# A change to a kernel

A Trainium2 kernel in raw Bass. Each change is traced through the code before it is run; then its result is given, and at the end why.

## The inputs

From the reference program:

~~~python
kernel_name = 'mk_adaln_ffn_d1_seqx_r4_1ecc4f'
~~~

The reference program's inputs, by name, type and shape:

~~~text
x: float32 [8, 256, 1024]
itok_B_2_6: int32 [8]
L0_cond_W_gate: float32 [2752, 1024]
L0_cond_W_up: float32 [2752, 1024]
L0_cond_W_down: float32 [1024, 2752]
L0_cond_A_gate: float32 [1, 16, 16, 1024]
L0_cond_B_gate: float32 [1, 16, 2752, 16]
L0_cond_A_up: float32 [1, 16, 16, 1024]
L0_cond_B_up: float32 [1, 16, 2752, 16]
L0_cond_A_down: float32 [1, 16, 16, 2752]
L0_cond_B_down: float32 [1, 16, 1024, 16]
L0_ffn_W_gate: float32 [1024, 8]
L0_ffn_b_gate: float32 [8]
L0_ffn_W_e: float32 [8, 1024, 1024]
L0_ffn_b_e: float32 [8, 1024]
~~~

## The kernel

This version passes the check below. Parts that the changes do not touch are left out, as marked.

~~~python
from contextlib import ExitStack
import concourse.bass as bass
from concourse import mybir
F32 = mybir.dt.float32
F32R = mybir.dt.float32r
BF16 = mybir.dt.bfloat16
I32 = mybir.dt.int32
U32 = mybir.dt.uint32
ALU = mybir.AluOpType
ACT = mybir.ActivationFunctionType
AX = mybir.AxisListType
T = 2048
H = 1024
F = 2752
NG = 4
NC = 22
# ... lines 17 to 24 stand in the diff
         (0, 6): S2 + 17, (0, 7): S2 + 18, (1, 0): S2 + 19, (1, 1): S2 + 20, (1, 2): S2 + 21}
class Jobs:
    def __init__(self):
        self.jobs = []
    def add(self, key, fn, *args):
        self.jobs.append((key, len(self.jobs), fn, args))
    def run(self, eng):
        for _, _, fn, args in sorted(self.jobs, key=lambda j: j[:2]):
# ... lines 33 to 37 left out
def unit_down(g, h, j):
    return g * NU + S2 + 11 * h + j
# ... lines 40 to 54 left out
def build(nc, xp, xn, wp, agu, bgu, bdn, itok, wgt, wgb, bg, we, be, cst_f, cst_i, ident_d, ut_d, out):
    pieces = piece_list()
    at = {p: i for i, p in enumerate(pieces)}
    LT = [(12 + t, h, t % 2) for h in range(2) for t in range(4)]
    LT_AT = {(q, h): m for m, (q, h, _) in enumerate(LT)}
    NP = len(pieces)
    ctx = ExitStack()
    with ctx:
        def sb(name, shape, dt):
            return ctx.enter_context(nc.sbuf_tensor(name, shape, dt))
        def sem(name):
            return ctx.enter_context(nc.semaphore(name))
# ... lines 67 to 70 left out
        RN = LO + 2 * LA
        R = sb("R", [128, RN], F32R)
        ring = sb("ring", [128, RW * 2048], F32R)
        TT = sb("TT", [96, 3, 512], F32R)
        raw = sb("raw", [128, RW, 1024], F32)
        AB = sb("AB", [128, 2240], F32)
        braw = AB[0:96, 0:1024].rearrange("p (a n) -> p a n", a=2)
        araw = AB[:, 1024:2240].rearrange("p (a n) -> p a n", a=2)
        ybuf = sb("ybuf", [128, 4, 1024], F32)
        sbuf2 = sb("sbuf2", [128, 4, 512], F32)
        ytp = sb("ytp", [128, 1024], F32)
        ident = sb("ident", [128, 128], F32)
        ut = sb("ut", [128, 256], BF16)
        cf = sb("cf", [128, 352], F32)
        ci = sb("ci", [128, 32], F32)
        wg_s = sb("wg_s", [128, 8, 8], F32)
        bg_s = sb("bg_s", [128, 8], F32)
        Lp = sb("Lp", [128, 2, 4, 8], F32)
        Lg = sb("Lg", [128, 16, 8], F32)
        mx = sb("mx", [128, 16, 8], F32)
        mi = sb("mi", [128, 16, 8], U32)
        lorai = sb("lorai", [128, 8], I32)
        loraf = sb("loraf", [128, 8], F32)
# ... lines 94 to 102 stand in the diff
        PS = ctx.enter_context(nc.psum_tensor("PS", [128, 8, 512], F32))
        def x_t(part, k):
            return R[:, XO + part * 4096 + k * 512: XO + part * 4096 + (k + 1) * 512]
        def act_t(c, part):
            o = AO + c * 1024 + part * 512
            return R[:, o:o + 512]
        def b_t(slot):
            return R[0:96, BO + slot * 512: BO + (slot + 1) * 512]
        def a_t(b):
            return R[:, LO + b * LA: LO + (b + 1) * LA]
        def ring_t(n, part):
            o = (n % RW) * 2048 + part * 1024
            return ring[:, o:o + 1024]
# ... lines 116 to 118 left out
        s_w0, s_w0h, s_w0l = sem("s_w0"), sem("s_w0h"), sem("s_w0l")
        s_c = sem("s_c")
        s_cb = sem("s_cb")
        s_init = sem("s_init")
        s_idx = sem("s_idx")
        s_raw = [sem(f"s_raw{i}") for i in range(RW)]
        s_hi, s_lo = sem("s_hi"), sem("s_lo")
        s_pe = sem("s_pe")
        s_silu, s_a, s_ah = sem("s_silu"), sem("s_a"), sem("s_ah")
        s_act, s_u21 = sem("s_act"), sem("s_u21")
        s_braw = [sem("s_braw0"), sem("s_braw1")]
        s_bh, s_bl = sem("s_bh"), sem("s_bl")
        s_ar, s_lh, s_ll = sem("s_ar"), sem("s_lh"), sem("s_ll")
# ... lines 132 to 138 stand in the diff
        s_x0 = sem("s_x0")
# ... lines 140 to 145 stand in the diff
        s_bias, s_zc, s_ba = sem("s_bias"), sem("s_zc"), sem("s_ba")
        s_gd = [sem(f"s_gd{i}") for i in range(3)]
        s_tp, s_tc, s_tlo = sem("s_tp"), sem("s_tc"), sem("s_tlo")
        s_blk, s_zr, s_sc = sem("s_blk"), sem("s_zr"), sem("s_sc")
# ... lines 150 to 159 stand in the diff
        block = ctx.enter_context(nc.Block())
        def logit_unit(o):
            return 2 * (o // 3)
        @block.sync
        def _(sp):
            def load(i):
                kind, a, b = pieces[i]
                if i >= RW:
                    sp.wait_ge(s_lo, i - RW + 1)
                if kind == "x":
                    src = xp[a * 4 + b]
                elif kind == "w":
                    src = wp[b]
                else:
                    src = we[a, b]
                sp.dma_start(raw[:, i % RW, :], src).then_inc(s_raw[i % RW], 16)
# ... lines 176 to 179 left out
                return "w", g + 1, logit_unit(4 * (s - 2) + 3) + 7
            def load_wb(n):
                if n >= 2:
                    sp.wait_ge(s_lm, 4 * (n - 1))
                sp.dma_start(ytp[:, (n % 2) * 512:(n % 2) * 512 + 512],
# ... lines 185 to 195 stand in the diff
                             be[ex].partition_broadcast(128)).then_inc(s_bias, 16)
            sp.dma_start(raw[:, 0, 0:512], wp[0][:, 0:512]).then_inc(s_w0, 16)
            load(1)
            sp.dma_start(raw[:, 0, 512:1024], wp[0][:, 512:1024]).then_inc(s_raw[0], 16)
            sp.dma_start(lorai[:, :], itok.partition_broadcast(128)).then_inc(s_c, 16)
            sp.dma_start(ci[:, :], cst_i).then_inc(s_c, 16)
            load(2)
            for dst, src in ((ident[:, :], ident_d), (ut[:, :], ut_d), (cf[:, :], cst_f), (wg_s[:, :, :], wgt),
                             (bg_s[:, :], bg.partition_broadcast(128))):
                sp.dma_start(dst, src).then_inc(s_cb, 16)
# ... lines 206 to 217 left out
        def ioa(ap):
            return bass.IndirectOffsetOnAxis(ap=ap, axis=0)
        def gather_a(e, g):
            if g == 0:
                e.wait_ge(s_idx, 3)
            else:
                e.wait_ge(s_ll, 2 * g)
            for b in range(2):
                e.indirect_dma_start(out=araw[:, b, :], out_offset=None, in_=agu,
                                     in_offset=ioa(idx_a[:, 2 * g + b:2 * g + b + 1])).then_inc(s_ar, 16)
        def gather_b(e, g, i):
# ... lines 229 to 231 left out
            if i < NC:
                for b in range(2):
                    e.indirect_dma_start(out=braw[:, n % 2, b * 256:(b + 1) * 256], out_offset=None, in_=bgu,
                                         in_offset=ioa(idx_b[0:96, 2 * g + b, i:i + 1])).then_inc(s_braw[n % 2], 16)
            else:
                h, b = divmod(i - NC, 2)
                e.indirect_dma_start(out=braw[:, n % 2, :], out_offset=None, in_=bdn,
                                     in_offset=ioa(idx_d[0:96, 2 * g + b, h:h + 1])).then_inc(s_braw[n % 2], 16)
        def braw_value(n):
            return 16 * sum(2 if m % 26 < NC else 1 for m in range(n % 2, n + 1, 2))
        def b_use(g, i):
            if i < NC:
                return unit_up(g, i)
            return unit_down(g, (i - NC) // 2, 10)
        def store_y(e, g, h, t0, t1):
            e.wait_ge(s_ya, 4 * g + 2 * h + (t1 + 1) // 2)
# ... lines 248 to 254 stand in the diff
                e.dma_start(out[T:T + 128, :], xn[0:128, :]).then_inc(s_x0, 16)
        for g in range(NG):
            pool.add(g * NU - 30, gather_a, g)
            for i in range(26):
                n = g * 26 + i
                p2 = n - 2
                pool.add(b_use(p2 // 26, p2 % 26) - 6 if n >= 2 else -20, gather_b, g, i)
            pool.add(g * NU + 10, lambda e, g=g: (e.wait_ge(s_pe, g * NU + 6), copy_x(e, g)))
            pool.add(g * NU + NU - 11, store_y, g, 0, 0, 4)
            if g < NG - 1:
                pool.add(g * NU + NU - 0.5, store_y, g, 1, 0, 4)
# ... lines 266 to 302 stand in the diff
        act = Jobs()
        dve = Jobs()
        def arrived(e, i):
            e.wait_ge(s_raw[i % RW], 16 * (i // RW + 1))
        def piece_dst(i, part):
# ... lines 308 to 317 left out
        def split_hi(e, i):
            kind, a, b = pieces[i]
            if i == 0:
                e.wait_ge(s_w0, 16)
                e.activation(ring_t(0, 0)[:, 0:512], raw[:, 0, 0:512], ACT.Copy).then_inc(s_w0h, 1)
                return
            if i == 1:
                arrived(e, 1)
                e.activation(piece_dst(1, 0), raw[:, 1, :], ACT.Copy).then_inc(s_w0h, 1)
                arrived(e, 0)
                e.activation(ring_t(0, 0)[:, 512:1024], raw[:, 0, 512:1024], ACT.Copy).then_inc(s_hi, 2)
# ... lines 329 to 338 left out
            e.activation(piece_dst(i, 0), raw[:, i % RW, :], ACT.Copy).then_inc(s_hi, 1)
        def split_lo(e, i):
            if i == 0:
                e.wait_ge(s_w0h, 1)
                e.tensor_tensor(ring_t(0, 1)[:, 0:512], raw[:, 0, 0:512], ring_t(0, 0)[:, 0:512],
                                ALU.subtract).then_inc(s_w0l, 1)
                return
            if i == 1:
                e.wait_ge(s_w0h, 2)
                e.tensor_tensor(piece_dst(1, 1), raw[:, 1, :], piece_dst(1, 0), ALU.subtract).then_inc(s_w0l, 1)
                e.wait_ge(s_hi, 2)
                e.tensor_tensor(ring_t(0, 1)[:, 512:1024], raw[:, 0, 512:1024], ring_t(0, 0)[:, 512:1024],
                                ALU.subtract).then_inc(s_lo, 2)
                return
            e.wait_ge(s_hi, i + 1)
            e.tensor_tensor(piece_dst(i, 1), raw[:, i % RW, :], piece_dst(i, 0), ALU.subtract).then_inc(s_lo, 1)
# ... lines 355 to 367 left out
        def a_hi(e, g):
            e.wait_ge(s_ar, 32 * (g + 1))
            e.wait_ge(s_init, 1)
            e.wait_ge(s_ba, 1)
            if g:
                e.wait_ge(s_pe, unit_down(g - 1, 0, 1) + 1)
            for b in range(2):
                e.activation(grp(a_t(b), 0), araw[:, b, :].rearrange("p (q m) -> p q m", m=16),
                             ACT.Copy).then_inc(s_lh, 1)
        def a_lo(e, g):
            for b in range(2):
                e.wait_ge(s_lh, 2 * g + b + 1)
                e.tensor_tensor(grp(a_t(b), 16), araw[:, b, :].rearrange("p (q m) -> p q m", m=16),
                                grp(a_t(b), 0), ALU.subtract).then_inc(s_ll, 1)
        def b_hi(e, n):
# ... lines 383 to 385 left out
            e.activation(b_t(n % 2), braw[:, n % 2, :], ACT.Copy).then_inc(s_bh, 1)
        def b_lo(e, n):
            e.wait_ge(s_bh, n + 1)
            m = b_t(n % 2)[32:64, :]
            e.tensor_tensor(m, braw[32:64, n % 2, :], m, ALU.subtract).then_inc(s_bl, 1)
# ... lines 391 to 396 left out
        def t_lo(e, g):
            e.wait_ge(s_th, 6 * g + 4)
            for q in range(2):
                e.scalar_tensor_tensor(out=TT[64:96, q, :], in0=PS[32 * q:32 * q + 32, 2, :], scalar=0.5,
                                       in1=TT[0:32, q, :], op0=ALU.mult, op1=ALU.subtract).then_inc(s_tl, 1)
        def td_hi(e, g):
            e.wait_ge(s_t, 2 * g + 2)
            for r in range(2):
                e.activation(TT[32 * r:32 * r + 32, 2, :], PS[0:32, 4, :], ACT.Copy, scale=0.5).then_inc(s_th, 1)
        def td_lo(e, g):
            e.wait_ge(s_th, 6 * g + 6)
            e.scalar_tensor_tensor(out=TT[64:96, 2, :], in0=PS[0:32, 4, :], scalar=0.5, in1=TT[0:32, 2, :],
                                   op0=ALU.mult, op1=ALU.subtract).then_inc(s_tl, 1)
        def silu(e, g, c):
# ... lines 411 to 414 left out
            bank = 2 * (c % 2)
            if c < NC - 1:
                e.activation(sbuf2[:, c % 2, :], PS[:, bank, :], ACT.Silu).then_inc(s_silu, 1)
            else:
                e.wait_ge(s_act, n)
                e.activation(sbuf2[0:64, c % 2, :], PS[0:64, bank, :], ACT.Silu).then_inc(s_silu, 1)
                e.activation(sbuf2[0:64, 2, :], PS[64:128, bank, :], ACT.Copy).then_inc(s_u21, 1)
        def gated(e, g, c):
            n = g * NC + c
            e.wait_ge(s_silu, n + 1)
            if n >= 2:
                e.wait_ge(s_act, n - 1)
            if c < NC - 1:
                e.wait_ge(s_pe, unit_up(g, c) + 1)
                e.tensor_tensor(sbuf2[:, 2 + c % 2, :], sbuf2[:, c % 2, :], PS[:, 2 * (c % 2) + 1, :],
                                ALU.mult).then_inc(s_a, 1)
            else:
                e.wait_ge(s_u21, g + 1)
                e.tensor_tensor(sbuf2[0:64, 2 + c % 2, :], sbuf2[0:64, c % 2, :], sbuf2[0:64, 2, :],
                                ALU.mult).then_inc(s_a, 1)
        def act_hi(e, g, c):
# ... lines 436 to 438 left out
            e.activation(act_t(c, 0)[0:p, :], sbuf2[0:p, 2 + c % 2, :], ACT.Copy).then_inc(s_ah, 1)
        def act_lo(e, g, c):
# ... lines 441 to 446 left out
            e.tensor_tensor(dst, sbuf2[0:p, 2 + c % 2, :], act_t(c, 0)[0:p, :], ALU.subtract).then_inc(s_act, 1)
        def y_out(e, g, h, tt, s):
            if tt < 3:
                e.wait_ge(s_z, g * 6 + h * 3 + tt + 1)
            else:
                e.wait_ge(s_pe, unit_down(g, h, 10) + 1)
            if g and h == 0:
                e.wait_ge(s_yst, 32 * g)
                e.wait_ge(s_lm, 64 * g)
            dst = ybuf[:, tt, h * 512:(h + 1) * 512]
            if s is s_ya:
                e.activation(dst, PS[:, 4 * h + tt, :], ACT.Copy).then_inc(s, 1)
            else:
                e.tensor_copy(dst, PS[:, 4 * h + tt, :]).then_inc(s, 1)
        def lt_copy(e, m):
            q, h, slot = LT[m]
            e.wait_ge(s_lt, m + 1)
            if m >= 2:
                e.wait_ge(s_lg, m - 1)
            e.activation(ytp[:, slot * 512:(slot + 1) * 512], PS[:, slot, :], ACT.Copy).then_inc(s_lc, 1)
# ... lines 467 to 475 left out
        def choice(e, g):
            e.wait_ge(s_L, 4 * (g + 1) if g < NG - 1 else 18)
            ts = slice(4 * g, 4 * g + 4)
            ids = mi[:, ts, 0:2].rearrange("p t (s o) -> p s t o", o=1)
            e.tensor_tensor(oh[:, :, ts, :], io8.rearrange("p (a b e) -> p a b e", a=1, b=1).to_broadcast([128, 2, 4, 8]),
                            ids.to_broadcast([128, 2, 4, 8]), ALU.is_equal).then_inc(s_oe, 1)
            e.wait_ge(s_oe, g + 1)
            e.tensor_tensor(msk[:, ts, :], oh[:, 0, ts, :], oh[:, 1, ts, :], ALU.add).then_inc(s_m, 1)
        def l_step(e, g, o):
# ... lines 485 to 494 left out
            e.tensor_tensor_reduce(out=PS[:, 5 + n % 3, :], in0=ybuf[:, tt, h * 512:(h + 1) * 512],
                                   in1=ytp[:, (s % 2) * 512:(s % 2) * 512 + 512], scale=1.0, scalar=0.0,
                                   op0=ALU.mult, op1=ALU.add, accum_out=Lp[:, h, tt, x:x + 1]).then_inc(s_lm, 1)
# ... lines 498 to 542 left out
        for q in range(12, 16):
            act.add(unit_down(NG - 1, 1, q - 11) + 0.06, lt_copy, LT_AT[q, 0])
            act.add(unit_down(NG - 1, 1, 10) + 0.2, lt_copy, LT_AT[q, 1])
            if q % 2:
                dve.add(unit_down(NG - 1, 1, 10) + 0.3, l_add, q - 1)
# ... lines 548 to 558 stand in the diff
                e.wait_ge(s_blk, b)
            tp = PS[:, 2 * (b % 2):2 * (b % 2) + 2, :].rearrange("p a n -> p (a n)")
            e.wait_ge(s_tlo, b)
            e.activation(ytp[:, :], tp, ACT.Copy)
            e.activation(ring_t(b % 2, 0), tp, ACT.Copy).then_inc(s_tc, 1)
        def blk_out(e, b):
            e.wait_ge(s_blk, b + 2)
            if b >= 2:
                e.wait_ge(s_sc, 16 * (b - 1))
            z = PS[:, 4 + 2 * (b % 2):6 + 2 * (b % 2), :]
            y = sbuf2[:, 2 * (b % 2):2 * (b % 2) + 2, :]
            e.activation(y, z, ACT.Copy).then_inc(s_zc, 1)
            e.wait_ge(s_ba, b + 2)
# ... lines 572 to 578 stand in the diff
            elif b < NB:
                with e.If(used > b):
                    fn(*args)
        @block.gpsimd
        def _(e):
            e.memset(R[:, LO:LO + LA].bitcast(F32), 0.0).then_inc(s_init, 1)
# ... lines 585 to 609 stand in the diff
                n[0] += 1
                ins.then_inc(s_v, 1)
                e.wait_ge(s_v, n[0])
            return link
        def adapter_rows(e):
            link = linker(e, 0)
            e.wait_ge(s_c, 32)
            link(e.tensor_copy(loraf[:, :], lorai[:, :]))
            link(e.scalar_tensor_tensor(out=idx_a[:, :], in0=loraf[:, :], scalar=128.0,
                                        in1=ci[:, 24:25].to_broadcast([128, 8]), op0=ALU.mult, op1=ALU.add))
            l3 = loraf[:, :].rearrange("p (b o) -> p b o", o=1)
            link(e.scalar_tensor_tensor(out=idx_b[:, :, :], in0=l3.to_broadcast([128, 8, NC]), scalar=352.0,
                                        in1=cB.rearrange("p (o c) -> p o c", o=1).to_broadcast([128, 8, NC]),
                                        op0=ALU.mult, op1=ALU.add))
            e.scalar_tensor_tensor(out=idx_d[:, :, :], in0=l3.to_broadcast([128, 8, 2]), scalar=32.0,
# ... lines 625 to 643 stand in the diff
                                 tri.rearrange("p (e j) -> p e j", j=8), ALU.mult))
            link(e.tensor_reduce(RT[:, 392:408], cmp2, AX.X, ALU.add))
# ... lines 646 to 651 stand in the diff
            with nc.allow_low_precision(reason="whole numbers under 2^13"):
                link(e.tensor_reduce(posi[:, 0, :].rearrange("p (s t) -> p s t", s=2), at_row, AX.X, ALU.add))
# ... lines 654 to 694 stand in the diff
                    i = at[("e", ex, k)]
                    arrived(e, i)
                    link(e.tensor_copy(s_w_t(ex, k, 0), raw[:, i % RW, :]))
                    e.tensor_tensor(s_w_t(ex, k, 1), raw[:, i % RW, :], s_w_t(ex, k, 0), ALU.subtract).then_inc(s_lo, 1)
        @block.tensor
        def _(e):
            def mm3(out_, hi, lo, whi, wlo, start, stop=False):
# ... lines 702 to 704 left out
            def lora_in(g):
                e.wait_ge(s_ll, 2 * g + 2)
# ... lines 707 to 722 left out
            def first(g, c, q):
                n = g * NU + 2 * c + q
                bank = 2 * (c % 2) + q
                m0 = g * NC + c
                e.wait_ge(*((s_w0l, 1) if n == 0 else (s_lo, at[("w", g, 2 * c + q)] + 1)))
# ... lines 728 to 738 left out
                for k in range(8):
# ... lines 740 to 742 left out
                    elif c == 0 and q == 0 and k % 2 == 0:
                        e.wait_ge(s_lo, at[("x", g, k // 2)] + 1)
# ... lines 745 to 747 left out
                if c == NC - 1:
                    lora_out(g, c, bank, 0, False)
                    lora_out(g, c, bank, 1, True).then_inc(s_pe, 1)
# ... lines 751 to 756 left out
                else:
                    lora_out(g, c, bank, q, True).then_inc(s_pe, 1)
            def lora_down_in(g, c):
                e.wait_ge(s_act, g * NC + c + 1)
                if c == 0 and g:
                    e.wait_ge(s_ya, 4 * g)
                for part in range(2 if c < NC - 1 else 1):
                    for b in range(2):
                        m = e.matmul(PS[:, 4, b * 256:(b + 1) * 256], a_t(b)[:, (16 + c) * 32:(16 + c) * 32 + 128],
                                     act_t(c, part)[:, b * 256:(b + 1) * 256],
                                     start=(c == 0 and part == 0 and b == 0), stop=(c == NC - 1),
                                     skip_group_check=True)
                if c == NC - 1:
                    m.then_inc(s_t, 1)
            def down(g, h, j):
                n = unit_down(g, h, j)
                e.wait_ge(s_lo, at[("w", g, n - g * NU)] + 1)
                e.wait_ge(s_act, g * NC + 2 * j + 2 if h == 0 else g * NC + NC)
                if j == 0 and h == 0:
                    e.wait_ge(s_a, g * NC + NC - 1)
                if j == 0 and h == 1:
# ... lines 778 to 783 stand in the diff
                    o = PS[:, 4 * h + tt, :]
                    ts = slice(tt * 128, (tt + 1) * 128)
                    whi, wlo = (x[:, cc * 512:(cc + 1) * 512] for x in w)
                    if c < NC - 1:
                        return mm3(o, act_t(c, 0)[:, ts], act_t(c, 1)[:, ts], whi, wlo, start=(c == 0))
# ... lines 789 to 799 left out
                e.wait_ge(s_bl, g * 26 + NC + 2 * h + 2)
# ... lines 801 to 811 left out
            def logit_turn(m):
# ... lines 813 to 822 left out
                i.then_inc(s_lt, 1)
            def logit_sum(m):
# ... lines 825 to 827 left out
                for k in range(4):
                    i = e.matmul(PS[:, 2 + (q - 12) // 2, col:col + 8],
                                 ytp[:, slot * 512 + k * 128:slot * 512 + (k + 1) * 128], wg_s[:, 4 * h + k, :],
                                 start=(k == 0 and h == 0 and q % 2 == 0), stop=(k == 3 and h == 1),
                                 skip_group_check=True)
                i.then_inc(s_lg, 1)
            for g in range(NG):
                for c in range(NC):
                    first(g, c, 0)
                    if c < NC - 1:
                        first(g, c, 1)
                    if c:
                        lora_down_in(g, c - 1)
                for h in range(2):
                    for j in range(11):
# ... lines 843 to 848 stand in the diff
                            if 2 <= j <= 5:
                                logit_sum(LT_AT[10 + j, 0])
            last = [LT_AT[12 + t, 1] for t in range(4)]
            logit_turn(last[2])
            logit_sum(last[1])
# ... lines 854 to 900 stand in the diff
                    e.wait_ge(s_tc, b + 1)
                    e.wait_ge(s_tlo, b + 1)
                e.wait_ge(s_lo, ready)
                if b >= 2:
                    e.wait_ge(s_zc, b - 1)
                def products(ks):
                    for k in ks:
                        kk = slice(k * 128, (k + 1) * 128)
# ... lines 909 to 915 stand in the diff
                if b < 31:
                    turn(b + 1)
# ... lines 918 to 924 stand in the diff
def tables():
    import numpy as np
    p = np.arange(128)
# ... lines 928 to 934 stand in the diff
    cf[:, 144:208] = (e[None, :] < e[:, None]).reshape(-1)
    cf[:, 208:336] = np.arange(128)
    cf[:, 336] = 2049 + p
    ci = np.zeros((128, 32), np.float32)
    ci[:, 0:22] = ((p % 16) * 22)[:, None] + np.arange(22)
    ci[:, 22:24] = ((p % 16) * 2)[:, None] + np.arange(2)
    ci[:, 24] = p
    ut = np.concatenate([(p[:, None] < p[None, :]), np.ones((128, 128), bool)], 1)
    return cf, ci, np.eye(128, dtype=np.float32), ut
def kernel(**inputs):
# ... lines 945 to 967 left out
    bgt, but, bdt = (A["L0_cond_B_" + n][0].transpose(0, 2, 1) for n in ("gate", "up", "down"))
    z = np.zeros((16, 16, 64), np.float32)
    bgt = np.concatenate([bgt, z], 2).reshape(16, 16, 22, 1, 128)
    but = np.concatenate([but[:, :, :2688], z, but[:, :, 2688:]], 2).reshape(16, 16, 22, 1, 128)
# ... lines 972 to 976 left out
    cf, ci, ident, ut = tables()
# ... lines 978 to 990 left out
~~~

## The check

Each version is built for the chip and then run in the instruction-level simulator with its race detector on. The run must end, and the outputs must be finite and agree with the reference within bounds. A version can fail by a data race, a semaphore race, a deadlock, NaN or inf, wrong values, a read of memory that it has not written, or a refusal by the build. The simulator fills memory that was never written with NaN and refuses most reads of bytes that still belong to an earlier tile. The race detector takes semaphore waits and drains, with what follows from them, as order. Queue order serves between TensorE's matmuls and transposes, except in the row-tile case below; on another engine it does not order a compute instruction's write after an earlier compute instruction's read, whatever the distance. It also counts as data races, when nothing orders them, two engines on one PSUM bank and 32-partition quadrant, reads included; two matmuls from different row tiles of one tiling mode into one bank and quadrant; and two Pool instructions in which different Q7 cores both read or both write the same 16 partitions, the cores being counted from each operand's start partition. A wait on an engine's compute instruction covers its earlier compute instructions. Most reads of SBUF or PSUM bytes last written under another tensor's name are refused, padding included.

## Change 1, to the kernel above

~~~diff
--- before.py
+++ after.py
@@ -17,8 +17,8 @@
 NU = 65
 S2 = 43
 NE = 8
-NB = 39
-NBP = 40
+ET = 12
+NB = 41
 RW = 3
 XAT = [S2 + 4, S2 + 7, S2 + 10, S2 + 13]
 EARLY = {(0, 0): S2 + 3, (0, 1): S2 + 5, (0, 2): S2 + 7, (0, 3): S2 + 9, (0, 4): S2 + 15, (0, 5): S2 + 16,
@@ -94,9 +94,9 @@
         idx_a = sb("idx_a", [128, 8], U32)
         idx_b = sb("idx_b", [128, 8, NC], U32)
         idx_d = sb("idx_d", [128, 8, 2], U32)
-        gidx = sb("gidx", [128, NBP], U32)
-        sidx = sb("sidx", [128, NBP], U32)
-        meta = sb("meta", [128, 128], I32)
+        gidx = sb("gidx", [128, NB], U32)
+        sidx = sb("sidx", [128, NB], U32)
+        meta = sb("meta", [128, 136], I32)
         msk = sb("msk", [128, 16, 8], BF16)
         oh = sb("oh", [128, 2, 16, 8], BF16)
         posi = sb("posi", [128, 3, 32], U32)
@@ -132,7 +132,7 @@
         s_t, s_th, s_tl = sem("s_t"), sem("s_th"), sem("s_tl")
         s_z = sem("s_z")
         s_ya, s_yd = sem("s_ya"), sem("s_yd")
-        s_yst = sem("s_yst")
+        s_yst, s_y0, s_y1 = sem("s_yst"), sem("s_y0"), sem("s_y1")
         s_lt, s_lc, s_lg, s_L = sem("s_lt"), sem("s_lc"), sem("s_lg"), sem("s_L")
         s_wb = [sem("s_wb0"), sem("s_wb1")]
         s_lm = sem("s_lm")
@@ -140,6 +140,8 @@
         s_v = sem("s_v")
         s_m = sem("s_m")
         s_rk = sem("s_rk")
+        s_ep, s_er, s_ee = sem("s_ep"), sem("s_er"), sem("s_ee")
+        s_ge = [sem("s_ge0"), sem("s_ge1")]
         s_oe, s_pos, s_ob = sem("s_oe"), sem("s_pos"), sem("s_ob")
         s_f, s_f0, s_f1 = sem("s_f"), sem("s_f0"), sem("s_f1")
         s_oh, s_pm, s_meta = sem("s_oh"), sem("s_pm"), sem("s_meta")
@@ -150,10 +152,10 @@
         y_d = nc.dram_tensor("y_scratch", (T, H), F32).ap()
         tok1 = cf[:, 0:16]
         io8 = cf[:, 16:24]
-        io40 = cf[:, 24:64]
         thr = cf[:, 64:80]
         tri = cf[:, 80:208]
         io128 = cf[:, 208:336]
+        io_b = io128[:, 0:NB]
         dump = cf[:, 336:337]
         cB = ci[:, 0:22]
         cD = ci[:, 22:24]
@@ -185,11 +187,12 @@
                              wgb[n % 16].partition_broadcast(128)).then_inc(s_wb[n % 2], 16)
             def load_bias(ex):
                 if ex < 2:
+                    sp.wait_ge(s_ee, 2)
                     sp.wait_ge(s_ll, 2 * NG)
                     sp.wait_ge(s_bl, 26 * NG)
                 else:
                     sp.wait_ge(s_meta, 1)
-                    sp.wait_ge(s_ba, sp.value_load(meta[0:1, 118 + ex:119 + ex], min_val=1, max_val=NB + 1))
+                    sp.wait_ge(s_ba, sp.value_load(meta[0:1, 3 * NB + ex - 2:3 * NB + ex - 1], min_val=1, max_val=NB + 1))
                 if ex:
                     sp.wait_ge(s_bias, 16 * ex)
                 sp.dma_start(AB[:, (ex % 2) * 1024:(ex % 2) * 1024 + 1024],
@@ -248,7 +251,7 @@
             e.wait_ge(s_yd, 4 * g + 2 * h + t1 // 2)
             cols = slice(h * 512, (h + 1) * 512)
             e.dma_start(y_d[g * 512 + t0 * 128:g * 512 + t1 * 128, cols].rearrange("(t p) n -> p t n", p=128),
-                        ybuf[:, t0:t1, cols]).then_inc(s_yst, 16)
+                        ybuf[:, t0:t1, cols]).then_inc(s_yst if t1 - t0 == 4 else s_y1 if t0 else s_y0, 16)
         def copy_x(e, g):
             e.dma_start(out[g * 512:(g + 1) * 512, :], xn[g * 512:(g + 1) * 512, :]).then_inc(s_x0, 16)
             if g == 0:
@@ -266,37 +269,53 @@
             else:
                 for t in range(4):
                     pool.add(g * NU + NU - 0.5, store_y, g, 1, t, t + 1)
-        OB = ring[:, 0:1280].rearrange("p (s t b) -> p s t b", s=2, b=NBP)
-        OR = ring[:, 1280:1280 + 4096].rearrange("p (q r) -> p q r", r=128)
+        flat = ybuf[:, :, :].rearrange("p a n -> p (a n)")
+        RT = flat[:, 0:672]
+        OR = flat[:, 672:2720].bitcast(BF16).rearrange("p (q r) -> p q r", r=128)
+        OB = flat[:, 2720:2720 + 32 * NB].bitcast(BF16).rearrange("p (s t a b) -> p s t a b", s=2, t=16, a=2)
         def block_hots(e):
             for s in range(2):
                 e.wait_ge(s_pos, s + 1)
-                e.tensor_tensor(OB[:, s], OB[:, s], tok1.rearrange("p (t b) -> p t b", b=1)
-                                .to_broadcast([128, 16, NBP]), ALU.mult).then_inc(s_ob, 1)
+                e.tensor_tensor(OB[:, s, :, 1], OB[:, s, :, 0], tok1[:, 0:1].rearrange("p (t b) -> p t b", b=1)
+                                .to_broadcast([128, 16, NB]), ALU.mult).then_inc(s_ob, 1)
+                e.wait_ge(s_ob, 2 * s + 1)
+                e.tensor_tensor(OB[:, s, :, 0], OB[:, s, :, 0], thr.rearrange("p (t b) -> p t b", b=1)
+                                .to_broadcast([128, 16, NB]), ALU.mult).then_inc(s_ob, 1)
         def gather_y(e, b):
-            if b == 0:
-                e.wait_ge(s_yst, 16 * (2 * NG + 3))
+            if b < 2:
+                e.wait_ge(s_ee, 2)
+                e.wait_ge(s_act, NG * NC)
+                e.wait_ge(s_yst, 16 * 2 * (NG - 1))
+                e.indirect_dma_start(out=early_y(b), out_offset=None, in_=y_d[0:128 * ET, :],
+                                     in_offset=ioa(gidx[:, b:b + 1])).then_inc(s_ge[b], 16)
+                return
+            if b == 2:
                 e.wait_ge(s_pm, 2)
-                e.wait_ge(s_x0, 16 * (NG + 1))
-                e.wait_ge(s_lt, 8)
-            if b >= 3:
+            if b >= 5:
                 e.wait_ge(s_tp, b - 2)
             e.indirect_dma_start(out=ybuf[:, b % 3, :], out_offset=None, in_=y_d,
                                  in_offset=ioa(gidx[:, b:b + 1])).then_inc(s_gd[b % 3], 16)
+        def early_y(b):
+            return sbuf2[:, 2 * b:2 * b + 2, :].rearrange("p a n -> p (a n)")
+        pool.add(unit_down(NG - 1, 0, 5), lambda e: (gather_y(e, 0), gather_y(e, 1)))
         def y_lo(e, b):
             e.wait_ge(s_tc, b + 1)
             e.tensor_tensor(ring_t(b % 2, 1), ytp[:, :], ring_t(b % 2, 0), ALU.subtract).then_inc(s_tlo, 1)
         def add_bias(e, b):
-            side = e.value_load(meta[0:1, b:b + 1], min_val=0, max_val=1)
-            ready = e.value_load(meta[0:1, 80 + b:81 + b], min_val=16, max_val=16 * NE)
+            side, ready = 0, 16
+            if b >= 2:
+                side = e.value_load(meta[0:1, b:b + 1], min_val=0, max_val=1)
+                ready = e.value_load(meta[0:1, 2 * NB + b:2 * NB + b + 1], min_val=16, max_val=16 * NE)
             e.wait_ge(s_zc, b + 1)
             e.wait_ge(s_bias, ready)
             z = sbuf2[:, 2 * (b % 2):2 * (b % 2) + 2, :].rearrange("p a n -> p (a n)")
-            e.tensor_tensor(z, z, AB[:, bass.ds(e.snap(side * 1024), 1024)], ALU.add).then_inc(s_ba, 1)
+            e.tensor_tensor(z, z, AB[:, bass.ds(e.snap(side * 1024), 1024)] if b >= 2 else AB[:, 0:1024], ALU.add).then_inc(s_ba, 1)
         def scatter(e, b):
             e.wait_ge(s_zr, b + 1)
             if b:
                 e.wait_ge(s_sc, 16 * b)
+            else:
+                e.wait_ge(s_x0, 16 * (NG + 1))
             e.indirect_dma_start(out=out, out_offset=ioa(sidx[:, b:b + 1]),
                                  in_=sbuf2[:, 2 * (b % 2):2 * (b % 2) + 2, :].rearrange("p a n -> p (a n)"),
                                  in_offset=None, compute_op=ALU.add).then_inc(s_sc, 16)
@@ -548,11 +567,10 @@
         dve.add(unit_down(NG - 1, 1, 10) + 0.31, choice, NG - 1)
         def blk_hi(e, b):
             if b == 0:
-                e.wait_ge(s_pm, 2)
                 e.wait_ge(s_f, 1)
-                e.activation(ring_t(0, 0)[:, 0:512], PS[:, 0, :], ACT.Copy).then_inc(s_f0, 1)
+                e.activation(ring_t(0, 0)[:, 0:512], PS[:, 6, :], ACT.Copy).then_inc(s_f0, 1)
                 e.wait_ge(s_tp, 1)
-                e.activation(ring_t(0, 0)[:, 512:1024], PS[:, 1, :], ACT.Copy).then_inc(s_tc, 1)
+                e.activation(ring_t(0, 0)[:, 512:1024], PS[:, 7, :], ACT.Copy).then_inc(s_tc, 1)
                 return
             e.wait_ge(s_tp, b + 1)
             if b >= 2:
@@ -572,7 +590,7 @@
             e.activation(y, y, ACT.Relu, scale=0.5).then_inc(s_zr, 1)
         def blocks_in_use(e):
             e.wait_ge(s_meta, 1)
-            return e.value_load(meta[0:1, 127:128], min_val=32, max_val=NB)
+            return e.value_load(meta[0:1, 3 * NB + 7:3 * NB + 8], min_val=32, max_val=NB)
         def when(e, used, b, fn, *args):
             if b < 32:
                 fn(*args)
@@ -585,25 +603,30 @@
             e.memset(R[:, LO + LA:RN].bitcast(F32), 0.0).then_inc(s_ba, 1)
             pool.run(e)
             block_hots(e)
+            y_lo(e, 1)
+            add_bias(e, 0)
+            scatter(e, 0)
+            for b in range(2, 4):
+                gather_y(e, b)
             used = blocks_in_use(e)
-            for b in range(3):
-                gather_y(e, b)
-            for b in range(NB):
+            for b in range(1, NB):
                 when(e, used, b + 1, y_lo, e, b + 1)
                 when(e, used, b + 3, gather_y, e, b + 3)
                 when(e, used, b, add_bias, e, b)
                 when(e, used, b, scatter, e, b)
-            e.wait_ge(s_sc, e.value_load(meta[0:1, 126:127], min_val=16 * 32, max_val=16 * NB))
+            e.wait_ge(s_sc, e.value_load(meta[0:1, 3 * NB + 6:3 * NB + 7], min_val=16 * 32, max_val=16 * NB))
         @block.scalar
         def _(e):
             act.run(e)
+            blk_hi(e, 0)
+            blk_hi(e, 1)
+            blk_out(e, 0)
             used = blocks_in_use(e)
-            for b in range(NB):
+            for b in range(2, NB):
                 when(e, used, b, blk_hi, e, b)
                 if b:
                     when(e, used, b - 1, blk_out, e, b - 1)
             when(e, used, NB - 1, blk_out, e, NB - 1)
-        RT = ytp
         def linker(e, n):
             n = [n]
             def link(ins):
@@ -625,19 +648,77 @@
                                    in1=cD.rearrange("p (o c) -> p o c", o=1).to_broadcast([128, 8, 2]),
                                    op0=ALU.mult, op1=ALU.add).then_inc(s_idx, 3)
         dve.add(-5.435, adapter_rows)
+        e_or = AB[:, 1024:1792].bitcast(BF16).rearrange("p (t r) -> p t r", r=128)
+        e_ob = AB[:, 1792:1816].bitcast(BF16).rearrange("p (t a b) -> p t a b", t=ET, a=2)
+        e_before = AB[:, 1820:1834]
+        e_rank = AB[:, 1834:1846]
+        e_pm = AB[:, 1846:1860]
+        short = loraf[:, 0:1]
+        def rows_of(e, link, pm_a, pm_b, pm, lo, hi):
+            n = hi - lo
+            link(e.tensor_copy(pm[:, 0:n], pm_a))
+            link(e.tensor_tensor(pm[:, 0:n], pm[:, 0:n], pm_b, ALU.add))
+            e.tensor_scalar(gidx[:, lo:hi], pm[:, 0:n], -1.0, 0.0, ALU.add, ALU.max)
+            link(e.tensor_scalar(pm[:, n:2 * n], pm[:, 0:n], 0.0, dump, ALU.is_equal, ALU.mult))
+            link(e.scalar_tensor_tensor(out=sidx[:, lo:hi], in0=pm[:, 0:n], scalar=-1.0, in1=pm[:, n:2 * n],
+                                        op0=ALU.add, op1=ALU.add))
+        def early_hots(e):
+            link = linker(e, 3)
+            e.wait_ge(s_ll, 2 * NG)
+            e.wait_ge(s_ep, 1)
+            link(e.memset(e_before, 0.0))
+            for t in range(ET):
+                link(e.tensor_tensor(e_before[:, t + 1:t + 2], e_before[:, t:t + 1], PS[:, 5, t:t + 1], ALU.add))
+            link(e.tensor_scalar(short, e_before[:, ET:ET + 1], -1.0, 256.0, ALU.mult, ALU.add))
+            link(e.tensor_scalar(short, short, 0.0, None, ALU.max))
+            link(e.tensor_tensor(e_rank, e_before[:, 0:ET], PS[:, 5, 16:16 + ET], ALU.add))
+            link(e.scalar_tensor_tensor(out=e_rank, in0=msk[:, 0:ET, 0], scalar=-4096.0, in1=e_rank,
+                                        op0=ALU.mult, op1=ALU.add))
+            with nc.allow_low_precision(reason="whole numbers under 2^13"):
+                link(e.tensor_scalar(posi[:, 0, 0:ET], e_rank, 4096.0, None, ALU.add))
+            e.tensor_scalar(posi[:, 1, 0:ET], posi[:, 0, 0:ET], 7, None, ALU.logical_shift_right)
+            link(e.tensor_scalar(posi[:, 2, 0:ET], posi[:, 0, 0:ET], 127, None, ALU.bitwise_and))
+            for a in range(2):
+                link(e.tensor_tensor(e_ob[:, :, a], io_b[:, 0:2].rearrange("p (o b) -> p o b", o=1).to_broadcast([128, ET, 2]),
+                                     posi[:, 1, 0:ET].rearrange("p (t o) -> p t o", o=1).to_broadcast([128, ET, 2]),
+                                     ALU.is_equal))
+            e.tensor_tensor(e_ob[:, :, 0], e_ob[:, :, 0],
+                            thr[:, 0:ET].rearrange("p (t b) -> p t b", b=1).to_broadcast([128, ET, 2]), ALU.mult)
+            link(e.tensor_tensor(e_ob[:, :, 1], e_ob[:, :, 1],
+                                 tok1[:, 0:1].rearrange("p (t b) -> p t b", b=1).to_broadcast([128, ET, 2]), ALU.mult))
+            e.tensor_tensor(e_or, io128.rearrange("p (o r) -> p o r", o=1).to_broadcast([128, ET, 128]),
+                            posi[:, 2, 0:ET].rearrange("p (t o) -> p t o", o=1).to_broadcast([128, ET, 128]),
+                            ALU.is_equal).then_inc(s_ee, 1)
+        E_LINKS = 3 + 1 + ET + 5 + 1 + 2 + 1
+        def early_rows(e):
+            e.wait_ge(s_ep, 2)
+            rows_of(e, linker(e, E_LINKS), PS[:, 5, 32:34], PS[:, 5, 34:36], e_pm, 0, 2)
+            e.tensor_copy(e_pm[:, 4:5], e_pm[:, 0:1]).then_inc(s_ee, 1)
+        dve.add(unit_down(NG - 1, 0, 1) + 0.62, early_hots)
+        dve.add(unit_down(NG - 1, 0, 4) + 0.62, early_rows)
         @block.vector
         def _(e):
             dve.run(e)
-            link = linker(e, 3)
+            link = linker(e, E_LINKS + 4)
             def bc(ap, shape):
                 return ap.to_broadcast(shape)
+            e.wait_ge(s_f0, 1)
+            e.tensor_tensor(ring_t(0, 1)[:, 0:512], PS[:, 6, :], ring_t(0, 0)[:, 0:512], ALU.subtract).then_inc(s_f1, 1)
+            e.wait_ge(s_tc, 1)
+            e.tensor_tensor(ring_t(0, 1)[:, 512:1024], PS[:, 7, :], ring_t(0, 0)[:, 512:1024],
+                            ALU.subtract).then_inc(s_tlo, 1)
             e.wait_ge(s_rk, 1)
+            e.wait_ge(s_yst, 16 * (2 * NG - 1))
+            e.wait_ge(s_y0, 16)
             rk = PS[:, 0, 0:136].rearrange("p (t e) -> p t e", e=8)
             cmp1 = RT[:, 256:384].rearrange("p (e j) -> p e j", j=16)
             cmp2 = RT[:, 256:384].rearrange("p (e j) -> p e j", j=8)
-            nb = RT[:, 384:392]
+            nb = RT[:, 660:668]
             cb, cbx = RT[:, 392:400], RT[:, 400:408]
-            link(e.tensor_tensor(cmp1, bc(rk[:, 16, :].rearrange("p (e o) -> p e o", o=1), [128, 8, 16]),
+            n_e = RT[:, 384:392]
+            e.tensor_copy(n_e, rk[:, 16, :])
+            link(e.tensor_tensor(n_e[:, 0:1], rk[:, 16, 0:1], short, ALU.add))
+            link(e.tensor_tensor(cmp1, bc(n_e.rearrange("p (e o) -> p e o", o=1), [128, 8, 16]),
                                  bc(thr.rearrange("p (o j) -> p o j", o=1), [128, 8, 16]), ALU.is_gt))
             link(e.tensor_reduce(nb, cmp1, AX.X, ALU.add))
             link(e.tensor_tensor(cmp2, bc(nb.rearrange("p (o j) -> p o j", o=1), [128, 16, 8]),
@@ -646,6 +727,7 @@
             R2 = RT[:, 408:536].rearrange("p (t e) -> p t e", e=8)
             link(e.scalar_tensor_tensor(out=R2, in0=bc(cbx.rearrange("p (o e) -> p o e", o=1), [128, 16, 8]),
                                         scalar=128.0, in1=rk[:, 0:16, :], op0=ALU.mult, op1=ALU.add))
+            link(e.tensor_scalar(R2[:, ET:16, 0], R2[:, ET:16, 0], short, None, ALU.add))
             at_row = RT[:, 0:256].rearrange("p (s t e) -> p s t e", s=2, e=8)
             link(e.tensor_tensor(at_row, oh[:, :, :, :], bc(R2.rearrange("p (o t) e -> p o t e", o=1), [128, 2, 16, 8]),
                                  ALU.mult))
@@ -654,41 +736,34 @@
             e.tensor_scalar(posi[:, 1, :], posi[:, 0, :], 7, None, ALU.logical_shift_right)
             link(e.tensor_scalar(posi[:, 2, :], posi[:, 0, :], 127, None, ALU.bitwise_and))
             for q in range(0, 32, 8):
+                if q == 0:
+                    e.wait_ge(s_y1, 48)
                 if q % 16 == 0:
-                    e.tensor_tensor(OB[:, q // 16], bc(io40.rearrange("p (o b) -> p o b", o=1), [128, 16, NBP]),
-                                    bc(posi[:, 1, q:q + 16].rearrange("p (t o) -> p t o", o=1), [128, 16, NBP]),
+                    e.tensor_tensor(OB[:, q // 16, :, 0], bc(io_b.rearrange("p (o b) -> p o b", o=1), [128, 16, NB]),
+                                    bc(posi[:, 1, q:q + 16].rearrange("p (t o) -> p t o", o=1), [128, 16, NB]),
                                     ALU.is_equal).then_inc(s_pos, 1)
                 e.tensor_tensor(OR[:, q:q + 8, :], bc(io128.rearrange("p (o r) -> p o r", o=1), [128, 8, 128]),
                                 bc(posi[:, 2, q:q + 8].rearrange("p (q o) -> p q o", o=1), [128, 8, 128]),
                                 ALU.is_equal).then_inc(s_oh, 1)
-            eb = RT[:, 672:712]
-            cm2 = RT[:, 0:320].rearrange("p (b e) -> p b e", e=8)
-            link(e.tensor_tensor(cm2, bc(io40.rearrange("p (b o) -> p b o", o=1), [128, NBP, 8]),
-                                 bc(cb.rearrange("p (o e) -> p o e", o=1), [128, NBP, 8]), ALU.is_ge))
+            eb = RT[:, 536:577]
+            cm2 = RT[:, 0:8 * NB].rearrange("p (b e) -> p b e", e=8)
+            link(e.tensor_tensor(cm2, bc(io_b.rearrange("p (b o) -> p b o", o=1), [128, NB, 8]),
+                                 bc(cb.rearrange("p (o e) -> p o e", o=1), [128, NB, 8]), ALU.is_ge))
             link(e.tensor_reduce(eb, cm2, AX.X, ALU.add))
             link(e.tensor_scalar(eb, eb, 7.0, None, ALU.min))
-            link(e.tensor_copy(meta[:, 80:80 + NBP], eb))
-            link(e.tensor_scalar(meta[:, 0:NBP], meta[:, 80:80 + NBP], 1, None, ALU.bitwise_and))
-            link(e.tensor_scalar(meta[:, 80:80 + NBP], eb, 16.0, 16.0, ALU.mult, ALU.add))
-            link(e.tensor_scalar(meta[:, NBP:2 * NBP], eb, 8.0, float(NP - 56), ALU.mult, ALU.add))
-            link(e.tensor_scalar(meta[:, 126:127], cb[:, 7:8], 16.0, None, ALU.mult))
-            link(e.tensor_copy(meta[:, 127:128], cb[:, 7:8]))
-            e.tensor_scalar(meta[:, 120:126], cb[:, 0:6], 1.0, None, ALU.add).then_inc(s_meta, 1)
+            link(e.tensor_copy(meta[:, 2 * NB:3 * NB], eb))
+            link(e.tensor_scalar(meta[:, 0:NB], meta[:, 2 * NB:3 * NB], 1, None, ALU.bitwise_and))
+            link(e.tensor_scalar(meta[:, 2 * NB:3 * NB], eb, 16.0, 16.0, ALU.mult, ALU.add))
+            link(e.tensor_scalar(meta[:, NB:2 * NB], eb, 8.0, float(NP - 56), ALU.mult, ALU.add))
+            link(e.tensor_scalar(meta[:, 3 * NB + 6:3 * NB + 7], cb[:, 7:8], 16.0, None, ALU.mult))
+            link(e.tensor_copy(meta[:, 3 * NB + 7:3 * NB + 8], cb[:, 7:8]))
+            e.tensor_scalar(meta[:, 3 * NB:3 * NB + 6], cb[:, 0:6], 1.0, None, ALU.add).then_inc(s_meta, 1)
             e.wait_ge(s_rk, 2)
-            pm1, isz = RT[:, 712:752], RT[:, 752:792]
-            PM = PS[:, 1, 0:NBP]
-            e.tensor_scalar(gidx[:, :], PM, -1.0, 0.0, ALU.add, ALU.max).then_inc(s_pm, 1)
-            e.tensor_scalar(pm1, PM, -1.0, None, ALU.add)
-            link(e.tensor_scalar(isz, PM, 0.0, dump, ALU.is_equal, ALU.mult))
-            e.tensor_tensor(sidx[:, :], pm1, isz, ALU.add).then_inc(s_pm, 1)
-            e.wait_ge(s_f0, 1)
-            e.tensor_tensor(ring_t(0, 1)[:, 0:512], PS[:, 0, :], ring_t(0, 0)[:, 0:512], ALU.subtract).then_inc(s_f1, 1)
-            e.wait_ge(s_tc, 1)
-            e.tensor_tensor(ring_t(0, 1)[:, 512:1024], PS[:, 1, :], ring_t(0, 0)[:, 512:1024],
-                            ALU.subtract).then_inc(s_tlo, 1)
+            rows_of(e, link, PS[:, 1, 2:NB], PS[:, 1, NB + 2:2 * NB], RT[:, 577:655], 2, NB)
+            e.tensor_copy(RT[:, 656:657], RT[:, 577:578]).then_inc(s_pm, 2)
             for ex in range(1, NE):
                 if ex >= 2:
-                    e.wait_ge(s_blk, e.value_load(meta[0:1, 118 + ex:119 + ex], min_val=1, max_val=NB + 1))
+                    e.wait_ge(s_blk, e.value_load(meta[0:1, 3 * NB + ex - 2:3 * NB + ex - 1], min_val=1, max_val=NB + 1))
                 for k in range(8):
                     if (ex, k) in EARLY:
                         continue
@@ -778,6 +853,8 @@
                     e.wait_ge(s_tl, 3 * g + 3)
                     if g:
                         e.wait_ge(s_lm, 64 * g)
+                    if g == NG - 1:
+                        e.wait_ge(s_ee, 2)
                 w = [ring_t(n, 0), ring_t(n, 1)]
                 def part(tt, cc):
                     c = 2 * j + cc
@@ -843,6 +920,17 @@
                         down(g, h, j)
                         if h == 0 and j == 0:
                             lora_down_in(g, NC - 1)
+                        if g == NG - 1 and h == 0 and j == 1:
+                            e.wait_ge(s_m, NG - 1)
+                            e.matmul(PS[:, 5, 0:ET], ut[:, 128:256], msk[:, 0:ET, 0], start=True, stop=True)
+                            e.matmul(PS[:, 5, 16:16 + ET], ut[:, 0:128], msk[:, 0:ET, 0],
+                                     start=True, stop=True).then_inc(s_ep, 1)
+                        if g == NG - 1 and h == 0 and j == 4:
+                            e.wait_ge(s_ee, 1)
+                            for t in range(ET):
+                                m = e.matmul(PS[:, 5, 32:36], e_or[:, t, :], e_ob[:, t].rearrange("p a b -> p (a b)"),
+                                             start=(t == 0), stop=(t == ET - 1))
+                            m.then_inc(s_ep, 1)
                         if g == NG - 1 and h == 1:
                             if 1 <= j <= 4:
                                 logit_turn(LT_AT[11 + j, 0])
@@ -854,47 +942,49 @@
             logit_turn(last[3])
             logit_sum(last[2])
             logit_sum(last[3])
-            def keep_warm(n):
-                for _ in range(n):
-                    e.matmul(PS[:, 5, 0:256], ut[:, 0:128], ut[:, :], start=True, stop=True)
-            keep_warm(12)
-            e.wait_ge(s_m, 4)
-            rk = PS[:, 0, 0:136].rearrange("p (t e) -> p t e", e=8)
-            for t in range(16):
-                n_ = 16 - t
-                e.matmul(rk[:, t + 1:17, :], ut[:, 128:256],
-                         msk[:, t:t + 1, :].to_broadcast([128, n_, 8]), start=(t == 0), stop=False,
-                         skip_group_check=True)
-            e.matmul(rk[:, 0:16, :], ut[:, 0:128], msk[:, :, :], start=False, stop=True,
-                     skip_group_check=True).then_inc(s_rk, 1)
-            keep_warm(50)
-            for q in range(32):
-                if q % 16 == 0:
-                    e.wait_ge(s_ob, q // 16 + 1)
-                if q % 8 == 0:
-                    e.wait_ge(s_oh, q // 8 + 1)
-                m = e.matmul(PS[:, 1, 0:NBP], OR[:, q, :], OB[:, q // 16, q % 16, :], start=(q == 0), stop=(q == 31))
-            m.then_inc(s_rk, 1)
             def turn(b):
-                e.wait_ge(s_gd[b % 3], 16 * (b // 3 + 1))
-                if b >= 2:
+                if b < 2:
+                    e.wait_ge(s_ge[b], 16)
+                    src = early_y(b)
+                else:
+                    e.wait_ge(s_gd[b % 3], 16 * ((b - 2) // 3 + 1))
                     e.wait_ge(s_tc, b - 1)
+                    src = ybuf[:, b % 3, :]
+                bank = 2 * (b % 2) if b else 6
                 for k in range(8):
-                    m = e.transpose(PS[:, 2 * (b % 2) + k // 4, (k % 4) * 128:(k % 4 + 1) * 128],
-                                    ybuf[:, b % 3, k * 128:(k + 1) * 128], ident[:, :])
+                    m = e.transpose(PS[:, bank + k // 4, (k % 4) * 128:(k % 4 + 1) * 128],
+                                    src[:, k * 128:(k + 1) * 128], ident[:, :])
                     if b == 0 and k == 0:
                         m.then_inc(s_blk, 1)
                     if b == 0 and k == 3:
                         m.then_inc(s_f, 1)
                 m.then_inc(s_tp, 1)
-            used = blocks_in_use(e)
-            keep_warm(35)
-            turn(0)
-            keep_warm(8)
+            def ranks():
+                e.wait_ge(s_m, 4)
+                rk = PS[:, 0, 0:136].rearrange("p (t e) -> p t e", e=8)
+                for t in range(16):
+                    n_ = 16 - t
+                    e.matmul(rk[:, t + 1:17, :], ut[:, 128:256],
+                             msk[:, t:t + 1, :].to_broadcast([128, n_, 8]), start=(t == 0), stop=False,
+                             skip_group_check=True)
+                e.matmul(rk[:, 0:16, :], ut[:, 0:128], msk[:, :, :], start=False, stop=True,
+                         skip_group_check=True).then_inc(s_rk, 1)
+            def table():
+                for q in range(32):
+                    if q % 16 == 0:
+                        e.wait_ge(s_ob, q // 8 + 2)
+                    if q % 8 == 0:
+                        e.wait_ge(s_oh, q // 8 + 1)
+                    m = e.matmul(PS[:, 1, 0:2 * NB], OR[:, q, :], OB[:, q // 16, q % 16].rearrange("p a b -> p (a b)"),
+                                 start=(q == 0), stop=(q == 31))
+                m.then_inc(s_rk, 1)
             def one(b):
-                side = e.value_load(meta[0:1, b:b + 1], min_val=0, max_val=1)
-                ready = e.value_load(meta[0:1, NBP + b:NBP + b + 1], min_val=NP - 56, max_val=NP)
-                off = e.snap(side * 16384)
+                if b >= 2:
+                    side = e.value_load(meta[0:1, b:b + 1], min_val=0, max_val=1)
+                    ready = e.value_load(meta[0:1, NB + b:NB + b + 1], min_val=NP - 56, max_val=NP)
+                    off = e.snap(side * 16384)
+                else:
+                    off, ready = 0, at["e", 0, 7] + 1
                 if b == 0:
                     e.wait_ge(s_f1, 1)
                 else:
@@ -909,7 +999,11 @@
                         hi, lo = ring_t(b % 2, 0)[:, kk], ring_t(b % 2, 1)[:, kk]
                         for n in range(2):
                             o = PS[:, 4 + 2 * (b % 2) + n, :]
-                            w = [R[:, bass.ds(off + (k * 2048 + p * 1024 + n * 512), 512)] for p in range(2)]
+                            w0 = k * 2048 + n * 512
+                            if b < 2:
+                                w = [R[:, w0 + p * 1024:w0 + p * 1024 + 512] for p in range(2)]
+                            else:
+                                w = [R[:, bass.ds(off + (w0 + p * 1024), 512)] for p in range(2)]
                             m = mm3(o, hi, lo, w[0], w[1], start=(k == 0), stop=(k == 7))
                     return m
                 products(range(4))
@@ -918,7 +1012,13 @@
                 if b == 0:
                     e.wait_ge(s_tlo, 1)
                 products(range(4, 8)).then_inc(s_blk, 1)
-            for b in range(NB):
+            turn(0)
+            ranks()
+            one(0)
+            table()
+            one(1)
+            used = blocks_in_use(e)
+            for b in range(2, NB):
                 if b >= 31:
                     when(e, used, b + 1, turn, b + 1)
                 when(e, used, b, one, b)
@@ -928,7 +1028,6 @@
     cf = np.zeros((128, 352), np.float32)
     cf[:, 0:16] = 128 * np.arange(16) + p[:, None] + 1
     cf[:, 16:24] = np.arange(8)
-    cf[:, 24:64] = np.arange(40)
     cf[:, 64:80] = 128 * np.arange(16)
     e = np.arange(8)
     cf[:, 80:144] = (e[None, :] <= e[:, None]).reshape(-1)
~~~

### Trace

1. Diff in order.
   - Constants: `ET = 12`, `NB = 41`; `NBP` goes.
   - `gidx`, `sidx` are 41 wide, `meta` 136.
   - New semaphores: `s_y0`, `s_y1`, `s_ep`, `s_er`, `s_ee`, `s_ge`.
   - `io_b` replaces `io40`.
   - `load_bias` gains `s_ee`; meta offsets move.
   - `store_y` splits its semaphore.
   - `RT`, `OR`, `OB` move from `ytp` and `ring` into `ybuf`.
   - `block_hots` makes two products per half.
   - Blocks 0 and 1 are gathered early into `sbuf2`; `add_bias`, `scatter`, `blk_hi` and the engine loops peel them.
   - `early_hots` and `early_rows` use AB, `loraf`, PSUM bank 5 and `s_v`.
   - The rank code pads expert 0 with `short` through `n_e`.
   - The tensor engine gets two early matmul groups, `ranks`, `table`, and `turn(0)` on banks 6 and 7.

2. Sizes. `RT` is floats 0:672 of `flat`. `OR` is 672:2720, or 4096 bf16 = 32*128. `OB` is 2720:4032, or 2624 bf16 = 2*16*2*41. All fit 4096. Inside RT: `n_e` 384:392, `cb` and `cbx` 392:408, `R2` 408:536, `eb` 536:577, pm 577:655, `nb` 660:668. No two live ranges collide. `meta` ends at 3*41+7 = 130. `e_or` is 1536 bf16 and `e_ob` 48, both exact.

3. Are the ybuf bytes free when RT and OR are written? DVE waits `s_yst` 112. Full stores number 2*3+1 = 7, so 112 is the total. `s_y0` 16 covers tile 0, and `s_y1` 48 comes before OB and OR. Logit transposes read ybuf too, but `s_rk` 1 follows the PE's `s_m` 4, hence `choice(3)` and the logits. Closed.

4. Do the new gathers overwrite tables? `gather_y(2)` fills flat 2048:3072, over OR and OB, after `s_pm` 2. That follows `s_rk` 2, the last table read. Block 3 fills `ybuf[:, 0]` over RT, and the copy carrying `s_pm` is DVE's last RT access. The y_d stores are covered too, since DVE waited for all three store semaphores before signalling `s_pm`. `s_gd`: b = 2, 3, 4 want 16; b = 5 wants 32; block 5 waits `s_tp` 3, which `turn(2)` gives.

5. Early gather. It waits `s_ee` 2, `s_act` 88 and `s_yst` 96. On Pool it sits at unit 48 of group 3, before the h=0 store at unit 54, so only six stores can have counted. sbuf2's last readers precede `s_act` 88. Later `blk_out(0)` waits `s_blk` 2, past `turn(0)`; `blk_out(1)` waits 3, past `turn(1)`. Index range is 0..1535, inside `y_d[0:128 * ET]`. Closed.

6. Early tables. `early_hots` waits `s_ll` 8, after the last araw reader. Bias 1 waits `s_ee` 2 before reusing AB. Links: 1 memset, 12 prefixes, 2 for `short`, 2 for rank, 1 plus 1 for posi, 2 compares, 1 product = 22; 3+22 = 25 = `E_LINKS`. `rows_of` has 4, matching `E_LINKS + 4`. The `s_v` values therefore agree. Each in-place step here, such as both writes of `short`, is linked.

7. Bank 5. Could a logit product still write it? `e.wait_ge(s_m, NG - 1)` needs `choice(2)`, which waits `s_L` 12; the dependence of `s_L` on the `l_step` writes is in lines left out, but these logits are their sums. Two start matmuls use separate columns, and the Trainium skill's PSUM page says a start clears bits, not data. DVE reads finish before `s_ee` 1 permits the second group, and h=1 waits `s_ee` 2.

8. Values. `128*t` and `p+1` are each exact in bf16, and the two halves are added in fp32. Unselected tokens get rank+4096, hence block 32 or more, so no early match. Main ranks of tiles 12..15 for expert 0 move by `short` to at least 256, while the main table only fills columns 2:41. Worst padding is (4096+256)/128+7 = 41. Consistent.

9. Tail order. PE runs turn(0), ranks, one(0) with turn(1), table, one(1). DVE first waits `s_f0` and `s_tc` 1, which need only turn(0). Pool's `block_hots` needs `s_pos`, given after `s_rk` 1; `s_ob` 2 and 4 match `q // 8 + 2`. one(1) writes banks 6 and 7 after `s_tlo` 2, which follows both their readers. turn(2) writes banks 0 and 1 after `s_pm`. No cycle appears.

10. Neighbours in the new rank code: `e.tensor_copy(n_e, rk[:, 16, :])` writes RT columns 384:392, then at once `link(e.tensor_tensor(n_e[:, 0:1], rk[:, 16, 0:1], short, ALU.add))` writes column 384. Is anything between? The copy is not wrapped in `link`, has no `then_inc`, and no wait precedes the second write. The link's wait comes after the second instruction. Both run on VectorE and touch the same 4 bytes on 128 partitions.

11. Does queue order serve there? The check takes semaphore waits and drains as order, and gives queue order to TensorE's matmuls and transposes, except in the row-tile case. The Trainium skill's VectorE page says the per-op DRAIN is a start-to-start gap, not a visibility fence, and that it does not make the same engine's read-after-write safe. It measures read-after-write, not two writes. If the copy landed last, column 384 would lose `short`. Nothing printed orders the pair, and it happens on every run.

12. Weighing. Sizes, semaphore counts, bank hand-overs and arithmetic hold. The early gather, riskiest in reach, closes on `s_act` and `s_yst`. The unlinked double write of `n_e[:, 0:1]` remains, the one overlapping pair without a wait. The forecast is a data race reported there; the doubt is whether the detector accepts in-order writes of one engine.

Verdict before the run: it fails with a data race (chance of passing: 42 in 100).

### Result

The version failed with a data race.

~~~text
RaceCondition: Single-core race (core 0)
WRITE(ybuf) without proper synchronization with prior op WRITE(ybuf) which is DVE instruction #1074, but this WRITE is only synchronized with DVE instructions through #1071.
Prior Instruction I-7551 : DVE TensorCopy wait:S[s_y0]>=16 out=[dt.float32@ybuf_set+384:[[4096, 128], [1, 8]]] in=[dt.float32@PS_set+128:[[4096, 128], [1, 8]]] 
Current Instruction I-7552 : DVE TensorTensor out=[dt.float32@ybuf_set+384:[[4096, 128], [1, 1]]] in=[dt.float32@PS_set+128:[[4096, 128], [1, 1]], dt.float32@loraf_set:[[8, 128], [1, 1]]] op=AluOpType.add  update:S[s_v]++1
~~~

## Trying a fix

Steps 10 and 11 found it. I-7551 is `e.tensor_copy(n_e, rk[:, 16, :])`, eight floats at `ybuf` column 384; I-7552 is the `short` sum on column 384, synchronized only through #1071, before copy #1074. The two writes must be ordered or made disjoint; disjoint needs no wait.

~~~diff
--- before.py
+++ after.py
@@ -717,5 +717,5 @@
             cb, cbx = RT[:, 392:400], RT[:, 400:408]
             n_e = RT[:, 384:392]
-            e.tensor_copy(n_e, rk[:, 16, :])
+            e.tensor_copy(n_e[:, 1:8], rk[:, 16, 1:8])
             link(e.tensor_tensor(n_e[:, 0:1], rk[:, 16, 0:1], short, ALU.add))
             link(e.tensor_tensor(cmp1, bc(n_e.rearrange("p (e o) -> p e o", o=1), [128, 8, 16]),
~~~

The copy now writes columns 385:392 and the sum alone writes 384, so each float has one writer. The sum's `link` wait also covers the earlier copy before `cmp1` reads all eight. No count, address or `s_v` value changes. The other unlinked pairs in the new printed code write separate bytes. What remains is a later fault in the tail that the stop hid, in the table, the gathers into `ybuf` or the peeled blocks. Chance of passing: 77 in 100.

The patched version passed the check.

The run confirms that the pair was the one fault the check finds; no chip ran the patched version. The patch cures it: column 384 has one writer, values are unchanged, and neither a wait nor any part of the change is given up. The existing `s_v` wait after the sum covers the copy before `cmp1`. The printed rank code shows no other double write to mend.

## Why change 1 failed

The deciding rule is the check's: semaphore waits and drains give order, and queue order serves between TensorE's matmuls and transposes, except in the row-tile case. The run applies it to two writes on VectorE. Before the change `cmp1` compared `rk[:, 16, :]` straight out of PSUM, so there was no `n_e` to write twice.

Whether a chip would be harmed is unclear: the Trainium skill's VectorE page measures stale reads after writes on one engine with no semaphore, while the pair here is two writes. Not run on a chip.

The trace in hindsight. Step 10 decided it, and step 11 supplied the rule and kept to what the VectorE page measures. Recounted: RT, OR and OB end at 672, 2720 and 4032; the links give 22 and 25; the full stores give 7 and 112; the padding gives 41. One sentence of step 6 is false: the in-place product on `e_ob[:, :, 0]` is not wrapped in `link`. It is harmless, because both compares before it are linked and the wait of the linked product after it covers it. Step 7 leans partly on left-out `l_step` and `s_L` lines, and says so. The result settles the closing doubt of step 12: the detector does report unordered writes of one engine. The patched version's pass, with no other hunk changed, supports in the simulator the closures of steps 3 to 9.

To carry over. When a change fills a range with one VectorE instruction and then overwrites part of it with a later one, check that a semaphore wait covering the first write, or a drain, stands between the two writes, or that their ranges are disjoint; a wait after the second does not order the pair.
